# A change to a kernel

A Trainium2 kernel in raw Bass. Each change is traced through the code before it is run; then its result is given, and at the end why.

## The inputs

The reference program's inputs, by name, type and shape:

~~~text
L0_attn_x: float32 [8, 512, 128]
L0_attn_Wq: float32 [128, 128]
L0_attn_bq: float32 [128]
L0_attn_Wk: float32 [128, 128]
L0_attn_bk: float32 [128]
L0_attn_Wv: float32 [128, 128]
L0_attn_bv: float32 [128]
L0_attn_Wo: float32 [128, 128]
L0_attn_bo: float32 [128]
L0_ffn_W1: float32 [8, 128, 512]
L0_ffn_b1: float32 [8, 512]
L0_ffn_W2: float32 [8, 512, 128]
L0_ffn_b2: float32 [8, 128]
L0_ffn_Wr: float32 [128, 8]
L0_ffn_br: float32 [8]
L1_attn_Wq: float32 [128, 128]
L1_attn_Wk: float32 [128, 128]
L1_attn_Wv: float32 [128, 128]
L1_attn_Wo: float32 [128, 128]
L1_ffn_router_w: float32 [16, 128]
L1_ffn_router_b: float32 [16]
L1_ffn_w1: float32 [16, 128, 512]
L1_ffn_b1: float32 [16, 512]
L1_ffn_w2: float32 [16, 512, 128]
L1_ffn_b2: float32 [16, 128]
~~~

## The kernel

This version passes the check below. Parts that the changes do not touch are left out, as marked.

~~~python
from contextlib import ExitStack
import concourse.bass as bass
import numpy as np
from concourse import mybir
ALU = mybir.AluOpType
ACT = mybir.ActivationFunctionType
F32 = mybir.dt.float32
BF16 = mybir.dt.bfloat16
I32 = mybir.dt.int32
U32 = mybir.dt.uint32
AX_X = mybir.AxisListType.X
P = 128
D = 128
BATCHES, SEQ = 8, 512
TOKENS = BATCHES * SEQ
NT = TOKENS // P
GT = SEQ // P
NG = NT // GT
HEADS = 16
HD = D // HEADS
DFF = 512
# ... lines 22 to 26 left out
E1, S1 = 16, CAPACITY // P
# ... lines 28 to 31 left out
REGION = TOKENS + S0 * P
PADDING = float(2 ** 20)
SPARE = MOE[0]["tiles"] * S0 * P - PAIRS
ROW = D + 1
# ... lines 36 to 40 left out
QK_ROWS = PRODUCTS * HD
STACK = 96
M_ROW = QK_ROWS
HALF = 64
GROUPS = NG * 4
# ... lines 46 to 55 stand in the diff
PAIR = 2
BLOCKS = 20
FRONTS = 4
KNOWN = 5
# ... lines 60 to 62 left out
    at, out = 0, {}
# ... lines 64 to 102 left out
    at, out = 0, {}
# ... lines 104 to 107 left out
def build(nc, x_in, cst_in, w_in, ex0_in, ex1_in, out):
    CL, CN = constant_layout()
# ... lines 110 to 112 left out
    with ctx:
        def sb(name, shape, dt=F32):
            return ctx.enter_context(nc.sbuf_tensor(name, shape, dt))
        def sem(name):
            return ctx.enter_context(nc.semaphore(name))
        X = sb("X", [P, NT, D])
        CST = sb("CST", [P, CN])
        WT = sb("WT", [P, WN])
        BST = sb("BST", [P, NT, 6])
# ... lines 122 to 126 left out
        XT = sb("XT", [P, 2, SEQ])
        PS = ctx.enter_context(nc.psum_tensor("PS", [P, 8 * 512], F32))
        def bank(n, a=0, b=512):
            return PS[:, 512 * n + a:512 * n + b]
        def cst(name):
            a, n = CL[name]
            return CST[:, a:a + n]
        def wt(name):
            a, n = WL[name]
            return WT[:, a:a + n]
        ident = cst("ident")
# ... lines 138 to 156 left out
        cv = Carver()
# ... lines 158 to 160 left out
        WF = cv([GT, E1])
        OH = cv([2, GT, E1])
        PL = cv([2, GT, E1])
# ... lines 164 to 169 left out
        SLOT = cv([2, NT], U32)
        SEG = cv([E0 + NG * E0 + 1])
# ... lines 172 to 175 left out
        CNT = cv([E0], I32)
# ... lines 177 to 179 left out
        TAKEN = cv([E0])
        XRB = cv([2, 2, GT, ROW])
        RKB = cv([2, GT * E0])
        shared = cv.at
        XR = cv([2, NT, ROW])
        WE = cv([RING, WROW])
# ... lines 186 to 193 left out
        cv = Carver()
        cv.at = shared
        QS = cv([QK_RING, 4, SEQ], BF16)
        KS = cv([QK_RING, 4, SEQ], BF16)
        PT = cv([2, 4, GT, SEQ])
# ... lines 199 to 211 stand in the diff
        QT = cv([2, SEQ])
        QR = cv([2, SEQ])
        QP = cv([PARTS, 2, SEQ], BF16)
        cv = Carver()
        cv.at = behind
# ... lines 217 to 231 left out
        BUFS = [nc.dram_tensor("dispatched0", (E0 * REGION + SPARE, ROW), F32).ap(),
                nc.dram_tensor("dispatched1", (E1 * REGION, ROW), F32).ap(),
                nc.dram_tensor("dispatched2", (E1 * REGION, ROW), F32).ap()]
# ... lines 235 to 243 left out
        s_batch = [sem(f"batch_dispatched{u}") for u in range(2)]
        s_stats, s_rk = sem("batch_stats_ready"), sem("ranks_copied")
        s_lg, s_lgc = sem("logits_done"), sem("logits_copied")
# ... lines 247 to 263 left out
        s_proj, s_rope, s_rot = sem("projected"), sem("rope_read"), sem("qk_roped")
        s_hi, s_r1, s_mid, s_lo = sem("hi_part"), sem("rest1"), sem("mid_part"), sem("lo_part")
# ... lines 266 to 274 left out
        s_mid0, s_lo0 = sem("first_mid_half"), sem("first_lo_half")
        s_va, s_fill = sem("v_copied"), sem("stack_filled")
        s_st = [sem(f"stack_in{r}") for r in range(QK_RING)]
        s_hi_in = [sem(f"upper_stack_in{r}") for r in range(HI_RING)]
# ... lines 279 to 285 stand in the diff
        s_lq, s_lqe, s_lqf = sem("lin_q_done"), sem("lin_q_exp"), sem("lin_q_ready")
        s_lk, s_lke, s_lkf = sem("lin_kv_done"), sem("lin_k_exp"), sem("lin_k_ready")
        s_lv, s_kv, s_bd = sem("lin_v_ready"), sem("kv_done"), sem("kv_masked")
# ... lines 289 to 295 left out
        s_lmin, s_pl = sem("negative_part_ready"), sem("ranks_read")
# ... lines 297 to 372 left out
        def batch(n):
            return 0 <= n < NG
# ... lines 375 to 381 left out
            def many(self, *all_ins):
                for ins in all_ins:
                    ins.then_inc(self.s, 1)
                self.n += len(all_ins)
                self.eng.wait_ge(self.s, self.n)
        @block.sync
        def _(sp):
# ... lines 389 to 443 left out
                S, tiles, ex = m["S"], m["tiles"], ex_in[SUBLAYERS[L] == FFN1]
# ... lines 445 to 525 left out
            def attention(L):
# ... lines 527 to 535 stand in the diff
                        store_queries(b, n)
                        store_keys(b, n)
                for G in range(-1, GROUPS):
# ... lines 539 to 556 left out
        def _(pool):
# ... lines 558 to 570 left out
                S, tiles = m["S"], m["tiles"]
# ... lines 572 to 614 left out
            def linear(L):
# ... lines 616 to 632 left out
                for i in range(NG + 2):
# ... lines 634 to 638 left out
                        dispatch(i - 2, 1)
# ... lines 640 to 648 stand in the diff
                    pool.tensor_tensor(QP[:, 2], QR[:, :, :], QP[:, 1], ALU.subtract).then_inc(s_lo, 1)
                pool.wait_ge(s_fill, 2)
# ... lines 651 to 668 stand in the diff
                deviation(cols).then_inc(s_rs1, 1)
# ... lines 670 to 691 left out
            def route_rows(L, r):
# ... lines 693 to 698 left out
                for j in range(GT):
                    ins = pool.tensor_scalar(rows[:, 0, j, 0:D], X[:, t0 + j, :], MEAN[:, t0 + j:t0 + j + 1],
                                             RSTD[:, t0 + j:t0 + j + 1], ALU.subtract, ALU.mult)
# ... lines 702 to 711 stand in the diff
                m_ = MB[:, u].rearrange("p a b -> p (a b)")[:, 0:GT * E].rearrange("p (a b) -> p a b", a=GT)
                pool.wait_ge(s_mask, n)
                chain(pool.tensor_tensor(half[:, 0:2], m_[:, 0:2], m_[:, 2:4], ALU.add))
# ... lines 715 to 726 left out
                chain(pool.tensor_tensor(R1[:, 9:11, cols].unsqueeze(3), PL[:, :, :, 12:13], PL[:, :, :, 13:14],
                                         ALU.add))
# ... lines 729 to 740 stand in the diff
                elif kind == ATTN:
# ... lines 742 to 745 left out
        def _(act):
# ... lines 747 to 779 left out
                S, tiles = m["S"], m["tiles"]
# ... lines 781 to 849 left out
            def attention(L):
# ... lines 851 to 858 stand in the diff
                    act.wait_ge(s_r1, b)
                    act.activation(QP[:, 1], QR[:, :, :], ACT.Copy).then_inc(s_mid, 1)
                def batch_rows(r, n=7):
                    act.wait_ge(s_tr2, r + 1)
                    act.activation(XT[:, 1, :], bank(n), ACT.Copy).then_inc(s_xt2, 1)
                def ranks(r, n=7):
                    act.wait_ge(s_rank, NG * ffn_of(L + 1) + r + 1)
                    act.activation(RKB[:, r % 2, :], bank(n, 0, GT * E0), ACT.Copy).then_inc(s_rk, 1)
# ... lines 867 to 870 left out
                def last_rows():
                    rows = XRB[:, (NG - 1) % 2]
                    act.wait_ge(s_xs2, NG)
                    act.activation(rows[:, 1, :, 0:D], rows[:, 0, :, 0:D], ACT.Copy).then_inc(s_row, 1)
                def exp(G, j, k):
                    act.wait_ge(s_e, 16 * G + 4 * j + k + 1)
                    if k == 0 and j == 0 and G >= 2:
# ... lines 878 to 893 stand in the diff
                def step(G, j):
                    b, g = G // 4, G % 4
                    has_e = 0 <= G < GROUPS
                    if has_e:
# ... lines 898 to 905 stand in the diff
                        ranks(b - 3)
                    if j == 1 and G == GROUPS:
                        batch_rows(NG - 2, 0)
                    if j == 0 and G == GROUPS + 1:
                        ranks(NG - 2, 2)
                    if j == 2 and G == GROUPS + 2:
                        last_deviation()
                    if j == 3 and g == 2 and batch(b + 2):
# ... lines 914 to 922 stand in the diff
# ... lines 923 to 930 left out
            def linear(L):
# ... lines 932 to 945 left out
                def front_centre(b):
                    if b >= FRONTS:
                        act.wait_ge(s_l1t, b - 1)
                        centre(XS[:, b % 2], b, s_l1v, s_l1m, b + 1 - FRONTS)
                def front_scale(b):
                    if b >= FRONTS:
                        scale(XS[:, b % 2], b, s_l1m, s_l1d, s_l1x, b + 1 - FRONTS)
                    elif b >= 2:
                        front_single(b)
                def front_rows(b):
                    act.wait_ge(s_l1t, b + 1)
# ... lines 957 to 963 stand in the diff
                    if b >= 2:
                        act.wait_ge(s_lqf, b - 1)
                    act.activation(LQM[:, u], bank(1), ACT.Relu, scale=-1.0).then_inc(s_lmin, 1)
                    act.wait_ge(s_lk, b + 1)
                    if b >= 2:
# ... lines 969 to 974 stand in the diff
                def out_rows(b):
                    act.wait_ge(s_la, b + 1)
                    act.activation(LAT[:, b % 2], bank(7), ACT.Copy).then_inc(s_lat, 1)
                def batch_centre(r):
                    centre(XR[:, 0, r * GT:r * GT + GT], r, s_l2v, s_l2m, r + 1)
                def batch_scale(r):
                    scale(XR[:, 0, r * GT:r * GT + GT], r, s_l2m, s_l2d, s_l2x, r + 1)
                def batch_rows(r):
# ... lines 983 to 985 left out
                    act.activation(XT[:, 1, :], bank(0), ACT.Copy).then_inc(s_l2c, 1)
                def second_rows(r):
                    act.wait_ge(s_l2x, r + 1)
# ... lines 989 to 1013 stand in the diff
                elif kind == ATTN:
# ... lines 1015 to 1022 left out
        def _(pe):
            pe.wait_ge(s_cst, 16)
            def rank_tokens(out, b, E, n):
                pe.wait_ge(s_mask, n)
                m_ = MB[:, b % 2].rearrange("p a b -> p (a b)")[:, 0:GT * E]
                pe.matmul(out, before_bf[:, :], m_, start=True, stop=False)
                for j in range(GT - 1):
                    pe.matmul(out[:, E * (j + 1):E * GT].rearrange("p (a b) -> p a b", b=E), ones_bf[:, :],
                              m_[:, E * j:E * j + E].unsqueeze(1).to_broadcast((P, GT - 1 - j, E)),
                              start=False, stop=False)
                pe.matmul(out.rearrange("p (a b) -> p a b", b=E), ones_bf[:, :],
                          SUM[:, b, 0:E].unsqueeze(1).to_broadcast((P, GT, E)), start=False, stop=True)\
                  .then_inc(s_rank, 1)
# ... lines 1036 to 1049 left out
                def logits(b):
                    u = b % 2
                    pe.wait_ge(s_fc, b + 1)
                    if b >= 2:
                        pe.wait_ge(s_lgc, b - 1)
                    for j in range(GT):
                        mm = pe.matmul(bank(2 + u, E * j, E * j + E), XT[:, u, P * j:P * j + P], wr,
                                       start=True, stop=True)
                    mm.then_inc(s_lg, 1)
                def ranks(b):
                    rank_tokens(bank(4 + b % 2, 0, GT * E), b, E, b + 1)
# ... lines 1061 to 1077 left out
                E, S, tiles = m["E"], m["S"], m["tiles"]
# ... lines 1079 to 1181 left out
            def attention(L):
                def turn_front(b):
                    pe.wait_ge(s_xs, rows0(L) + b + 1)
                    for a in range(GT):
                        mm = pe.transpose(bank(7, P * a, P * a + P), XS[:, b % 2, a, :], ident)
                    mm.then_inc(s_tr, 1)
# ... lines 1188 to 1195 stand in the diff
                                       start=True, stop=True)
                    mm.then_inc(s_proj, 1)
# ... lines 1198 to 1204 left out
                def maxima(G, j, w):
                    n = 2 * j + w
                    head, a, r, z = n // GT, n % GT, G % QK_RING, G % HI_RING
                    if 8 * G + n >= 2:
                        pe.wait_ge(s_mr, 8 * G + n - 1)
                    pe.matmul(bank(2 * w), QS[0:HALF, r, head, P * a:P * a + P], KS[0:HALF, r, head, :],
                              start=True, stop=True)
# ... lines 1212 to 1241 stand in the diff
                def project(b):
                    pe.wait_ge(s_at, b + 1)
                    for a in range(GT):
                        mm = pe.matmul(bank(7, P * a, P * a + P), AT[:, P * a:P * a + P], wt("wo"),
                                       start=True, stop=True)
                    mm.then_inc(s_op, 1)
# ... lines 1248 to 1259 left out
                def route_ranks(r, n=7):
                    rank_tokens(bank(n, 0, GT * E0), r, E0, NG * fr + r + 1)
                def step(G, j, read):
                    b, g = G // 4, G % 4
# ... lines 1264 to 1270 stand in the diff
                        pe.wait_ge(s_mr, 8 * GROUPS)
                        turn_rows(NG - 2, 0)
                    if j == 2 and G == GROUPS:
# ... lines 1274 to 1276 left out
                    if j == 0 and G == GROUPS + 1:
# ... lines 1278 to 1284 stand in the diff
                    if j == 2 and g == 1 and batch(b - 2) and b - 2 != NG - 2:
                        pe.wait_ge(*read)
# ... lines 1287 to 1292 left out
                    if j == 1 and g == 2 and batch(b - 1):
                        pe.wait_ge(*read)
                        project(b - 1)
                        read = (s_od, b)
                    if j == 2 and g == 2 and batch(b + 2):
# ... lines 1298 to 1307 stand in the diff
                        H = G + AHEAD
                        if j == 0:
                            pe.wait_ge(s_st[H % QK_RING], LOADS * (H // QK_RING + 1))
# ... lines 1311 to 1331 stand in the diff
                        read = (s_rk, b - 1)
                    return read
# ... lines 1334 to 1337 left out
            def linear(L):
# ... lines 1339 to 1348 left out
                def queries(b):
                    pe.wait_ge(s_l1c, b + 1)
                    if b > 0:
                        pe.wait_ge(s_lqf, b)
                    pe.matmul(bank(1), wt("lq"), XT[:, 0, :], start=True, stop=True).then_inc(s_lq, 1)
                def keys_values(b):
                    if b > 0:
                        pe.wait_ge(s_lkf, b)
                    for j in range(GT):
                        mm = pe.matmul(PS[:, 1024 + 256 * j:1280 + 256 * j], XT[:, 0, P * j:P * j + P], wt("lkv"),
                                       start=True, stop=True)
                    mm.then_inc(s_lk, 1)
# ... lines 1361 to 1368 stand in the diff
                    mm.then_inc(s_kv, 1)
                def numerators(b):
                    pe.wait_ge(s_bd, b + 1)
# ... lines 1372 to 1385 left out
                def project(b):
                    pe.wait_ge(s_lat, b + 1)
                    for j in range(GT):
                        mm = pe.matmul(bank(7, P * j, P * j + P), LAT[:, b % 2, P * j:P * j + P], wt("lo"),
                                       start=True, stop=True)
                    mm.then_inc(s_lo2, 1)
# ... lines 1392 to 1397 left out
                def logits(r):
                    pe.wait_ge(s_l2c, r + 1)
                    if r + 1 < NG:
                        pe.wait_ge(s_bd, r + 2)
                    else:
                        pe.wait_ge(s_pl, NG + r)
                    for j in range(GT):
                        mm = pe.matmul(bank(4, E1 * j, E1 * j + E1), XT[:, 1, P * j:P * j + P], wt("r1"),
# ... lines 1406 to 1436 stand in the diff
                elif kind == ATTN:
# ... lines 1438 to 1441 left out
        def _(dve):
# ... lines 1443 to 1526 left out
            def normalise(L, i, u, *waits):
                for s, n in waits:
                    dve.wait_ge(s, n)
                for j in range(GT):
                    t = i * (2 * GT) + (GT * u + j)
                    ins = dve.tensor_scalar(XS[:, u, j, :], X[:, bass.ds(t, 1), :].rearrange("p a b -> p (a b)"),
# ... lines 1533 to 1557 stand in the diff
                    chain.n += 1
# ... lines 1559 to 1563 left out
                chain(dve.tensor_tensor_scan(SW[:, 2, 0:n + 1], cst("ones")[:, 0:n + 1], SW[:, 1, 0:n + 1], 0.0,
                                             ALU.mult, ALU.add))
# ... lines 1566 to 1623 left out
                dve.tensor_copy(before_bf[:, :], cst("before"))
                chain(dve.tensor_copy(ones_bf[:, :], cst("ones")))
# ... lines 1626 to 1646 left out
            def moe(L):
                f = ffn_of(L)
                m, T0 = moe_of(f), TILES0[ffn_of(L)]
                E, S, tiles = m["E"], m["S"], m["tiles"]
# ... lines 1651 to 1724 left out
                for c in range(1, last_step(L) + 1 if carries(L) else tiles + 1):
# ... lines 1726 to 1745 left out
                    if prepares(L):
# ... lines 1747 to 1749 left out
                        if c == FIRST + 1:
                            dve.wait_ge(s_st1, 1)
# ... lines 1752 to 1762 stand in the diff
# ... lines 1763 to 1797 left out
            def attention(L):
# ... lines 1799 to 1802 left out
                def norm_front(b):
                    normalise(L, b // 2, b % 2, (s_rs1, b))
                def maxima(G, j, w):
# ... lines 1806 to 1808 left out
                    dve.tensor_reduce(MX[:, G % 2, head:4:2, a],
                                      PS[:, 1024 * w:1024 * w + 1024].rearrange("p (a b) -> p a b", a=2),
                                      AX_X, ALU.max).then_inc(s_mr, 1)
# ... lines 1812 to 1834 stand in the diff
# ... lines 1835 to 1865 left out
# ... lines 1866 to 1876 stand in the diff
                        if b == NG:
                            last_rows()
                    if j == 2 and G == GROUPS:
                        for part in range(2):
# ... lines 1881 to 1892 stand in the diff
                        negmax(G + AHEAD)
                    if j == 1 and g == 0 and batch(b + 2) and b + 2 >= NG - 2:
                        combine_front(b + 2, 0)
                    if j == 3 and g == 1 and batch(b - 2) and b - 2 != NG - 2:
# ... lines 1897 to 1903 stand in the diff
                dve.wait_ge(s_od, NG)
            def linear(L):
# ... lines 1906 to 1914 left out
                def features(b):
                    u = b % 2
                    dve.wait_ge(s_lqe, b + 1)
                    if b >= 2:
                        dve.wait_ge(s_ln, b - 1)
                    dve.scalar_tensor_tensor(out=LQF[:, u], in0=bank(1), scalar=1.0, in1=LQE[:, u],
                                             op0=ALU.add, op1=ALU.max).then_inc(s_lqf, 1)
                    dve.wait_ge(s_lke, b + 1)
                    if b >= 2:
                        dve.wait_ge(s_kv, b - 1)
                    dve.scalar_tensor_tensor(out=LKF[:, u],
                                             in0=PS[:, 1024:2048].rearrange("p (a b) -> p a b", a=GT)[:, :, 0:D],
                                             scalar=1.0, in1=LKE[:, u], op0=ALU.add, op1=ALU.max).then_inc(s_lkf, 1)
# ... lines 1928 to 1949 left out
                def choose(r):
# ... lines 1951 to 1953 left out
                    if r == NG - 1:
# ... lines 1955 to 1963 stand in the diff
                        gather(f - 1, i + 2, 1)
# ... lines 1965 to 1976 stand in the diff
                elif kind == ATTN:
# ... lines 1978 to 1980 left out
# ... lines 1981 to 1986 stand in the diff
    from concourse.bass_utils import run_bass_kernel_spmd as _run
    a = {k: np.asarray(v) for k, v in inputs.items()}
    turned = (np.arange(D) // HD) * HD + (np.arange(D) + HD // 2) % HD
# ... lines 1990 to 2028 left out
~~~

## The check

Each version is built for the chip and then run in the instruction-level simulator with its race detector on. The run must end, and the outputs must be finite and agree with the reference within bounds. A version can fail by a data race, a semaphore race, a deadlock, NaN or inf, wrong values, a read of memory that it has not written, or a refusal by the build. The simulator fills memory that was never written with NaN and refuses most reads of bytes that still belong to an earlier tile.

## Change 1, to the kernel above

~~~diff
--- before.py
+++ after.py
@@ -46,10 +46,13 @@
 QK_RING = 4
 HI_RING = 3
 AHEAD = 2
-V_RING = 3
+V_RING = 2
+VCOLS = 2 * (HD + 1)
+VPAIR = 3 * (HD + 1)
 EARLY = 8
 LATE = 16
 XCHUNKS = NG
+LRANK = 192
 ROUTER = E0 + GT * E0
 RING = 4
 XRING = 8
@@ -199,13 +202,12 @@
         assert cv.at >= behind
         QH = cv([HI_RING, 2, SEQ], BF16)
         KH = cv([HI_RING, 2, SEQ], BF16)
-        VA = cv([V_RING * GT, HEADS, HD + 1])
+        VA = cv([V_RING * GT, 2, 4, VPAIR])
         MX = cv([2, 4, GT])
-        NMB = cv([4 * GT], BF16)
-        NMF = cv([2, 4 * GT])
-        NMT = cv([P], BF16)
+        NMB = cv([2, 4 * GT], BF16)
+        NMT = cv([8 * GT], BF16)
         OT = cv([SEQ])
-        RD = cv([GT, 4])
+        RD = cv([GT, 4, 2])
         AO = cv([GT, D])
         AT = cv([SEQ])
         QF = cv([2, SEQ])
@@ -279,7 +281,7 @@
         s_nmi = [sem(f"max_rows_in{r}") for r in range(QK_RING)]
         s_e, s_exp = sem("scores_done"), sem("exp_done")
         s_m, s_mr = sem("max_scores_done"), sem("max_done")
-        s_nmf, s_nmp, s_nmt = sem("negmax_ready"), sem("negmax_transposed"), sem("negmax_copied")
+        s_nmt = sem("negmax_turned")
         s_av, s_ot = sem("av_done"), sem("av_copied")
         s_tp, s_td = sem("av_transposed"), sem("av_normalised")
         s_ap, s_at, s_op, s_od = sem("ao_transposed"), sem("at_copied"), sem("wo_done"), sem("residual_done")
@@ -527,9 +529,9 @@
                 def max_rows(G):
                     r = G % QK_RING
                     sp.wait_ge(s_nmt, G + 1)
-                    for k in range(2):
-                        sp.dma_start(QS[M_ROW + k:M_ROW + k + 1, r].rearrange("o h (a t) -> o (h a) t", t=P),
-                                     NMT[16 * k:16 * k + 16, :]).then_inc(s_nmi[r], 16)
+                    rows = QS[M_ROW:M_ROW + 2, r].rearrange("o h (a t) -> o (h a) t", t=P)
+                    for n in range(BLOCKS32):
+                        sp.dma_start(rows[:, :, 32 * n:32 * n + 32], NMT[32 * n:32 * n + 32, :]).then_inc(s_nmi[r], 16)
                 def store(b):
                     sp.wait_ge(s_lo, b)
                     for n in range(PARTS):
@@ -640,9 +642,14 @@
                     if batch(i):
                         deviation_of(i, s_l2v, s_l2d, i + 1)
             def attention(L):
-                def rotate(b):
-                    pool.wait_ge(s_rope, 4 * b + 4)
-                    pool.tensor_tensor(QF[:, :, :], QF[:, :, :], QT[:, :, :], ALU.add).then_inc(s_rot, 1)
+                def rotate(b, w):
+                    rc, rs = cst("rope_c"), cst("rope_s")
+                    pool.wait_ge(s_rope, 2 * b + w + 3)
+                    chain.many(pool.tensor_tensor(QT[0:HALF, w, :], QF[HALF:P, w, :], rs[HALF:P, :], ALU.mult),
+                               pool.tensor_tensor(QT[HALF:P, w, :], QF[0:HALF, w, :], rs[0:HALF, :], ALU.mult))
+                    chain(pool.tensor_tensor(QF[:, w, :], QF[:, w, :], rc, ALU.mult))
+                    pool.tensor_tensor(QF[:, w, :], QF[:, w, :], QT[:, w, :], ALU.subtract).then_inc(s_rot, 1)
+                def split(b):
                     pool.wait_ge(s_hi, b)
                     pool.tensor_tensor(QR[:, :, :], QF[:, :, :], QP[:, 0], ALU.subtract).then_inc(s_r1, 1)
                     pool.wait_ge(s_mid, b)
@@ -651,18 +658,29 @@
                 pool.wait_ge(s_st1, 1)
                 chain(pool.memset(SUM[:, 0], 0.0))
                 for b in range(-EARLY // 4, NG + 1):
+                    turned = batch(b + 1) and b + 1 > 0
                     if batch(b - 4):
-                        route_send(L + 1, b - 4, 16 * (b - 1) + 6)
+                        route_slots(L + 1, b - 4)
+                        route_send(b - 4, 0, 7, 16 * (b - 1) + 6)
+                    if turned:
+                        rotate(b + 1, 0)
+                    if batch(b - 4):
+                        route_send(b - 4, 7, 8, 16 * (b - 1) + 6)
+                    if batch(b + 2) and 1 < b + 2 < NG - 2:
+                        deviations(b + 2)
+                    if turned:
+                        rotate(b + 1, 1)
+                        split(b + 1)
                     if batch(b - 2):
                         route_rows(L + 1, b - 2)
-                    if batch(b + 1) and b + 1 > 0:
-                        rotate(b + 1)
-                    if batch(b + 2) and b + 2 > 1:
+                    if batch(b + 2) and b + 2 >= NG - 2:
                         deviations(b + 2)
-                route_send(L + 1, NG - 3)
-                route_send(L + 1, NG - 2)
+                for r in (NG - 3, NG - 2):
+                    route_slots(L + 1, r)
+                    route_send(r, 0, 8)
                 route_tags(L + 1, NG - 1)
-                route_send(L + 1, NG - 1)
+                route_slots(L + 1, NG - 1)
+                route_send(NG - 1, 0, 8)
             def deviations(b):
                 cols = slice(b * GT, b * GT + GT)
                 pool.wait_ge(s_st1, b + 1)
@@ -702,10 +720,9 @@
                 ins.then_inc(s_xs2, 1)
                 pool.wait_ge(s_xs2, r + 1)
                 pool.tensor_copy(rows[:, 1, :, 0:D], rows[:, 0, :, 0:D]).then_inc(s_row, 1)
-            def route_send(L, r, step=None):
+            def route_slots(L, r):
                 f, u, t0, E = ffn_of(L), r % 2, r * GT, E0
                 cols = slice(t0, t0 + GT)
-                rows = XRB[:, u]
                 w = RKB[:, u, :].rearrange("p (a b) -> p a b", a=GT)
                 half = PL[:, 0, :, 0:E]
                 n = NG * f + r + 1
@@ -729,12 +746,14 @@
                 pool.tensor_copy(SLOT[:, :, cols], R1[:, 9:11, cols]).then_inc(s_slot, 1)
                 pool.wait_ge(s_slot, n)
                 pool.wait_ge(s_row, n)
-                for j in range(GT):
-                    for k in range(2):
-                        if step is not None:
-                            pool.wait_ge(s_mr, min(2 * (step + 2 * j + k) + 8 * AHEAD, 8 * GROUPS))
-                        pool.indirect_dma_start(BUFS[0], bass.IndirectOffsetOnAxis(ap=SLOT[:, k, t0 + j:t0 + j + 1], axis=0),
-                                                rows[:, k, j, :], None).then_inc(s_batch[u], 16)
+            def route_send(r, first, end, step=None):
+                u, t0 = r % 2, r * GT
+                for i in range(first, end):
+                    j, k = i // 2, i % 2
+                    if step is not None:
+                        pool.wait_ge(s_mr, min(2 * (step + i) + 8 * AHEAD, 8 * GROUPS))
+                    pool.indirect_dma_start(BUFS[0], bass.IndirectOffsetOnAxis(ap=SLOT[:, k, t0 + j:t0 + j + 1], axis=0),
+                                            XRB[:, u, k, j, :], None).then_inc(s_batch[u], 16)
             for L, kind in enumerate(SUBLAYERS):
                 if kind in (FFN0, FFN1):
                     moe(L)
@@ -851,8 +870,15 @@
                 def front_rows(b):
                     act.wait_ge(s_tr, rows0(L) + b + 1)
                     act.activation(XT[:, 0, :], bank(7), ACT.Copy).then_inc(s_xt, 1)
+                def rope_in(b, w):
+                    act.wait_ge(s_proj, 3 * b + w + 3)
+                    if w == 0 and b == 1:
+                        act.wait_ge(s_lo0, 2)
+                    if w == 0 and b > 1:
+                        act.wait_ge(s_lo, b - 1)
+                    act.activation(QF[:, w, :], bank(7), ACT.Identity, bias=wt(("bq", "bk")[w])).then_inc(s_rope, 1)
                 def high_part(b):
-                    act.wait_ge(s_rot, b)
+                    act.wait_ge(s_rot, 2 * b)
                     act.wait_ge(s_qd, STORES * b)
                     act.activation(QP[:, 0], QF[:, :, :], ACT.Copy).then_inc(s_hi, 1)
                 def middle_part(b):
@@ -878,16 +904,11 @@
                         act.wait_ge(s_av, G - 1)
                     act.activation(PT[:, G % 2, j, k, :], bank(4 + k % 2),
                                    ACT.Exp, scale=float(1.0 / np.sqrt(HD))).then_inc(s_exp, 1)
-                def values(G):
-                    act.wait_ge(s_av, G + 1)
-                    if G > 0:
-                        act.wait_ge(s_tp, G)
+                def values(q):
+                    act.wait_ge(s_av, 2 * q + 2)
+                    if q > 0:
+                        act.wait_ge(s_tp, q)
                     act.activation(OT[:, :], bank(6), ACT.Copy).then_inc(s_ot, 1)
-                def negmax(G):
-                    act.wait_ge(s_nmp, G + 1)
-                    if G > 0:
-                        act.wait_ge(s_nmi[(G - 1) % QK_RING], 32 * ((G - 1) // QK_RING + 1))
-                    act.activation(NMT[0:32, :], bank(7, 0, P)[0:32, :], ACT.Copy).then_inc(s_nmt, 1)
                 def out_rows(b):
                     act.wait_ge(s_ap, b + 1)
                     act.activation(AT[:, :], bank(7), ACT.Copy).then_inc(s_at, 1)
@@ -898,8 +919,8 @@
                         exp(G, j, 0)
                     if j == 0 and g == 2 and batch(b - 1):
                         out_rows(b - 1)
-                    if j == 1 and 0 <= G + 1 < GROUPS:
-                        negmax(G + 1)
+                    if j == 0 and g == 3 and batch(b + 2):
+                        rope_in(b + 2, 0)
                     if has_e:
                         exp(G, j, 1)
                     if j == 0 and g == 0 and batch(b - 3) and b - 3 != NG - 2:
@@ -914,9 +935,12 @@
                         front_rows(b + 2)
                     if has_e:
                         exp(G, j, 2)
+                    if j == 2 and g == 3 and batch(b + 2):
+                        rope_in(b + 2, 1)
+                    if has_e:
                         exp(G, j, 3)
-                    if j == 3 and 0 <= G - 1 < GROUPS:
-                        values(G - 1)
+                    if j == 3 and 0 <= G - 1 < GROUPS and G % 2 == 0:
+                        values(G // 2 - 1)
                     if j == 2 and g == 1 and batch(b - 2) and b - 2 != NG - 2:
                         batch_rows(b - 2)
                         if b - 2 == NG - 1:
@@ -957,7 +981,7 @@
                     if b > 0:
                         act.wait_ge(s_lk, b)
                     act.activation(XT[:, 0, :], bank(0), ACT.Copy).then_inc(s_l1c, 1)
-                def features(b):
+                def negative_parts(b):
                     u = b % 2
                     kv = PS[:, 1024:2048].rearrange("p (a b) -> p a b", a=GT)
                     act.wait_ge(s_lq, b + 1)
@@ -969,6 +993,8 @@
                         act.wait_ge(s_kv, b - 1)
                     act.activation(LV[:, u, :, 0:D], kv[:, :, D:2 * D], ACT.Copy).then_inc(s_lv, 1)
                     act.activation(LKM[:, u], kv[:, :, 0:D], ACT.Relu, scale=-1.0).then_inc(s_lmin, 1)
+                def exps(b):
+                    u = b % 2
                     act.wait_ge(s_lmin, 2 * b + 2)
                     act.activation(LQE[:, u], LQM[:, u], ACT.Exp, scale=-1.0).then_inc(s_lqe, 1)
                     act.activation(LKE[:, u], LKM[:, u], ACT.Exp, scale=-1.0).then_inc(s_lke, 1)
@@ -989,25 +1015,30 @@
                     act.activation(XR[:, 1, r * GT:r * GT + GT, 0:D], XR[:, 0, r * GT:r * GT + GT, 0:D], ACT.Copy)\
                        .then_inc(s_row, 1)
                 front_rows(0)
-                features(0)
+                negative_parts(0)
+                exps(0)
                 front_rows(1)
                 for i in range(NG + 1):
                     if batch(i - 1):
+                        batch_centre(i - 1)
+                    if batch(i + 1):
+                        negative_parts(i + 1)
+                    if batch(i - 1):
                         batch_scale(i - 1)
                     if batch(i + 1):
-                        features(i + 1)
+                        exps(i + 1)
                     if batch(i - 1):
                         batch_rows(i - 1)
+                    if batch(i + 2):
+                        front_centre(i + 2)
                     if batch(i):
                         out_rows(i)
+                    if batch(i + 2):
+                        front_scale(i + 2)
                     if batch(i - 1):
                         second_rows(i - 1)
                     if batch(i + 2):
-                        front_centre(i + 2)
-                        front_scale(i + 2)
                         front_rows(i + 2)
-                    if batch(i):
-                        batch_centre(i)
             for L, kind in enumerate(SUBLAYERS):
                 if kind in (FFN0, FFN1):
                     moe(L)
@@ -1188,8 +1219,7 @@
                 def project_front(b, n):
                     if n == 0:
                         pe.wait_ge(s_xt, rows0(L) + b + 1)
-                    pe.matmul(bank(7), wt(("wq", "wqr", "wk", "wkr")[n]), XT[:, 0, :], start=True, stop=True)\
-                      .then_inc(s_proj, 1)
+                    pe.matmul(bank(7), wt(("wq", "wk")[n]), XT[:, 0, :], start=True, stop=True).then_inc(s_proj, 1)
                 def values_front(b):
                     for a in range(GT):
                         mm = pe.matmul(bank(7, P * a, P * a + P), XT[:, 0, P * a:P * a + P], wt("wv"),
@@ -1212,30 +1242,28 @@
                     pe.matmul(bank(2 * w + 1), QH[HALF:P, z, head, P * a:P * a + P], KH[HALF:P, z, head, :],
                               start=True, stop=True).then_inc(s_m, 1)
                 def weigh(G, k):
+                    q, o = G // 2, G % 2
                     if k == 0:
                         pe.wait_ge(s_exp, 16 * G + 16)
-                        if G > 0:
-                            pe.wait_ge(s_ot, G)
-                        else:
+                        if G == 0:
                             pe.wait_ge(s_av0, 1)
+                        elif o == 0:
+                            pe.wait_ge(s_ot, q)
                         if G % 4 == 0:
                             pe.wait_ge(s_va, G // 4 + 1)
                     for j in range(4):
-                        mm = pe.matmul(bank(6)[32 * j:32 * j + HD + 1, :], VA[:, G // 4 % V_RING * GT + k, G % 4 * 4 + j, :],
-                                       PT[:, G % 2, j, k, :], start=(k == 0), stop=(k == GT - 1))
+                        mm = pe.matmul(bank(6)[32 * j:32 * j + VCOLS, :],
+                                       VA[:, G // 4 % V_RING * GT + k, q % 2, j, (HD + 1) * o:(HD + 1) * o + VCOLS],
+                                       PT[:, G % 2, j, k, :], start=(o == 0 and k == 0), stop=(o == 1 and k == GT - 1))
                     if k == GT - 1:
                         mm.then_inc(s_av, 1)
-                def negmax(G):
-                    pe.wait_ge(s_nmf, G + 1)
-                    pe.transpose(bank(7, 0, P)[0:32, :], NMF.rearrange("p a b -> p (a b)"), ident)\
-                        .then_inc(s_nmp, 1)
-                def turn_values(G):
-                    pe.wait_ge(s_ot, G + 1)
+                def turn_values(q):
+                    pe.wait_ge(s_ot, q + 1)
                     for a in range(GT):
                         mm = pe.transpose(bank(7, P * a, P * a + P), OT[:, P * a:P * a + P], ident)
                     mm.then_inc(s_tp, 1)
                 def turn_out(b):
-                    pe.wait_ge(s_td, 4 * b + 4)
+                    pe.wait_ge(s_td, 2 * b + 2)
                     for a in range(GT):
                         mm = pe.transpose(bank(7, P * a, P * a + P), AO[:, a, :], ident)
                     mm.then_inc(s_ap, 1)
@@ -1264,7 +1292,7 @@
                     has_e, has_m, has_w = 0 <= G < GROUPS, 0 <= G + AHEAD < GROUPS, 0 <= G - 1 < GROUPS
                     if has_e:
                         if j == 0:
-                            pe.wait_ge(s_nmi[G % QK_RING], 32 * (G // QK_RING + 1))
+                            pe.wait_ge(s_nmi[G % QK_RING], 16 * BLOCKS32 * (G // QK_RING + 1))
                         scores(G, j, 0)
                         scores(G, j, 1)
                     if j == 0 and G == GROUPS:
@@ -1278,7 +1306,7 @@
                         route_ranks(NG - 2, 2)
                     if has_e:
                         scores(G, j, 2)
-                    if j == 1 and g == 0 and batch(b + 1) and b + 1 > 0:
+                    if j == 0 and g == 1 and batch(b + 1) and b + 1 > 0:
                         pe.wait_ge(*read)
                         values_front(b + 1)
                         read = (s_va, b + 2)
@@ -1298,10 +1326,10 @@
                         pe.wait_ge(*read)
                         turn_front(b + 2)
                         read = (s_xt, rows0(L) + b + 3)
-                    if j > 0 and g == 3 and batch(b + 2):
+                    if j == 2 and g == 3 and batch(b + 2):
                         pe.wait_ge(*read)
-                        project_front(b + 2, j)
-                        read = (s_rope, 4 * (b + 2) + j + 1)
+                        project_front(b + 2, 1)
+                        read = (s_rope, 2 * (b + 2) + 4)
                     if has_e:
                         scores(G, j, 3)
                     if has_m:
@@ -1311,21 +1339,17 @@
                             pe.wait_ge(s_hi_in[H % HI_RING], LOADS * (H // HI_RING + 1))
                         maxima(H, j, 0)
                         maxima(H, j, 1)
-                    if j == 0 and 0 <= G + 1 < GROUPS:
+                    if j == 1 and 0 <= G - 2 < GROUPS and G % 2 == 1:
                         pe.wait_ge(*read)
-                        negmax(G + 1)
-                        read = (s_nmt, G + 2)
-                    if j == 1 and 0 <= G - 2 < GROUPS:
-                        pe.wait_ge(*read)
-                        turn_values(G - 2)
-                        read = (s_td, G - 1)
+                        turn_values((G - 2) // 2)
+                        read = (s_td, (G - 2) // 2 + 1)
                     if j == 3 and g == 1 and batch(b - 1):
                         pe.wait_ge(*read)
                         turn_out(b - 1)
                         read = (s_at, b)
                     if j == 3 and g == 2 and batch(b + 2):
                         project_front(b + 2, 0)
-                        read = (s_rope, 4 * (b + 2) + 1)
+                        read = (s_rope, 2 * (b + 2) + 3)
                     if j == 3 and g == 3 and batch(b - 2) and b - 2 != NG - 2:
                         pe.wait_ge(*read)
                         route_ranks(b - 2)
@@ -1361,8 +1385,10 @@
                 def sums(b):
                     pe.wait_ge(s_lkf, b + 1)
                     pe.wait_ge(s_lv, b + 1)
+                    if b == 1:
+                        pe.wait_ge(s_bd, 1)
                     if b >= 2:
-                        pe.wait_ge(s_pl, NG + b - 1)
+                        pe.wait_ge(s_lgc, NG * f + b - 1)
                     for j in range(GT):
                         mm = pe.matmul(bank(4, 0, D + 1), LKF[:, b % 2, j, :], LV[:, b % 2, j, :],
                                        start=(j == 0), stop=(j == GT - 1))
@@ -1406,31 +1432,31 @@
                                        start=True, stop=True)
                     mm.then_inc(s_lg, 1)
                 def ranks(r):
-                    rank_tokens(bank(4, 0, GT * E1), r, E1, NG * f + r + 1)
+                    rank_tokens(bank(4, LRANK, LRANK + GT * E1), r, E1, NG * f + r + 1)
                 turn_front(0)
                 queries(0)
                 keys_values(0)
                 turn_front(1)
+                sums(0)
+                queries(1)
+                keys_values(1)
                 for i in range(NG + 1):
-                    if batch(i):
-                        sums(i)
-                    if batch(i + 1):
-                        queries(i + 1)
-                        keys_values(i + 1)
                     if batch(i):
                         numerators(i)
                     if batch(i - 1):
                         turn_rows(i - 1)
+                        logits(i - 1)
                     if batch(i):
                         turn_out(i)
+                        project(i)
+                    if batch(i + 1):
+                        sums(i + 1)
                     if batch(i - 1):
-                        logits(i - 1)
-                    if batch(i):
-                        project(i)
+                        ranks(i - 1)
                     if batch(i + 2):
                         turn_front(i + 2)
-                    if batch(i - 1):
-                        ranks(i - 1)
+                        queries(i + 2)
+                        keys_values(i + 2)
             for L, kind in enumerate(SUBLAYERS):
                 if kind in (FFN0, FFN1):
                     moe(L)
@@ -1533,25 +1559,24 @@
                                             MEAN[:, bass.ds(t, 1)], RSTD[:, bass.ds(t, 1)],
                                             ALU.subtract, ALU.mult)
                 ins.then_inc(s_xs, 1)
-            def rope(b, n):
+            def first_rope(n):
                 rc, rs = cst("rope_c"), cst("rope_s")
-                dve.wait_ge(s_proj, 5 * b + n + 1)
-                if n == 0 and b == 1:
-                    dve.wait_ge(s_lo0, 2)
-                if n == 0 and b > 1:
-                    dve.wait_ge(s_lo, b - 1)
+                dve.wait_ge(s_proj, n + 1)
                 to, bias, turn = ((QF, "bq", rc), (QT, "bqr", rs), (QF, "bk", rc), (QT, "bkr", rs))[n]
-                dve.scalar_tensor_tensor(out=to[:, n // 2, :], in0=bank(7 if b else 5 + n % 2 * 2), scalar=wt(bias), in1=turn,
+                dve.scalar_tensor_tensor(out=to[:, n // 2, :], in0=bank(5 + n % 2 * 2), scalar=wt(bias), in1=turn,
                                          op0=ALU.add, op1=ALU.mult).then_inc(s_rope, 1)
             def values_front(b):
                 t0 = b % V_RING * GT
-                dve.wait_ge(s_proj, 5 * b + 5)
+                dve.wait_ge(s_proj, 3 * b + 5)
                 if b >= V_RING:
                     dve.wait_ge(s_av, 4 * (b - V_RING) + 4)
-                dve.tensor_tensor(VA[:, t0:t0 + GT, :, 0:HD],
-                                  bank(7 if b else 5).rearrange("p (t h d) -> p t h d", t=GT, h=HEADS),
-                                  wt("bv").rearrange("p (h d) -> p h d", h=HEADS).unsqueeze(1)
-                                  .to_broadcast((P, GT, HEADS, HD)), ALU.add).then_inc(s_va, 1)
+                for o in range(2):
+                    ins = dve.tensor_tensor(
+                        VA[:, t0:t0 + GT, :, :, VCOLS * o:VCOLS * o + HD],
+                        bank(7 if b else 5).rearrange("p (t q o j d) -> p t q o j d", t=GT, q=2, o=2, j=4)[:, :, :, o],
+                        wt("bv").rearrange("p (q o j d) -> p q o j d", q=2, o=2, j=4)[:, :, o].unsqueeze(1)
+                        .to_broadcast((P, GT, 2, 4, HD)), ALU.add)
+                ins.then_inc(s_va, 1)
             def ceilings(counts, n):
                 for part in (SEG[:, E0 + n:E0 + n + 1], SW[:, 1, n:n + 1]):
                     dve.memset(part, 0.0).then_inc(s_dve, 1)
@@ -1752,11 +1777,11 @@
                             chain.many(*[dve.bn_aggr(LN[:, 0:10:9, t], BST[:, t, :]) for t in range(GT)])
                             inverse_deviation(0, s_d0)
                         if c == FIRST + 4:
-                            rope(0, 0)
-                            rope(0, 1)
+                            first_rope(0)
+                            first_rope(1)
                         if c == FIRST + 5:
-                            rope(0, 2)
-                            rope(0, 3)
+                            first_rope(2)
+                            first_rope(3)
                             first_add(0)
                         if c == FIRST + 6:
                             values_front(0)
@@ -1812,23 +1837,24 @@
                 def negmax(G):
                     mx = MX[:, G % 2].rearrange("p a b -> p (a b)")
                     dve.wait_ge(s_mr, 8 * G + 8)
+                    chain(dve.tensor_scalar(NMB[:, 0, :], mx, -1.0, None, ALU.mult))
+                    chain(dve.scalar_tensor_tensor(out=NMB[:, 1, :], in0=mx, scalar=-1.0, in1=NMB[:, 0, :],
+                                                   op0=ALU.mult, op1=ALU.subtract))
                     if G > 0:
-                        dve.wait_ge(s_nmp, G)
-                    chain(dve.tensor_scalar(NMB[:, :], mx, -1.0, None, ALU.mult))
-                    chain(dve.tensor_copy(NMF[:, 0, :], NMB[:, :]))
-                    dve.scalar_tensor_tensor(out=NMF[:, 1, :], in0=mx, scalar=-1.0, in1=NMB[:, :],
-                                             op0=ALU.mult, op1=ALU.subtract).then_inc(s_nmf, 1)
-                def normalised(G):
-                    gg = G % 4
-                    sums = bank(7).rearrange("p (a h r) -> p a h r", a=GT, h=4)
-                    dve.wait_ge(s_tp, G + 1)
-                    chain(dve.reciprocal(RD[:, :, :], sums[:, :, :, HD]))
-                    if gg == 0 and G >= 4:
-                        dve.wait_ge(s_ap, G // 4)
-                    dve.tensor_tensor(AO.rearrange("p a (h d) -> p a h d", h=HEADS)[:, :, 4 * gg:4 * gg + 4, :],
-                                      sums[:, :, :, 0:HD],
-                                      RD.unsqueeze(3).to_broadcast((P, GT, 4, HD)), ALU.mult)\
-                       .then_inc(s_td, 1)
+                        dve.wait_ge(s_nmi[(G - 1) % QK_RING], 16 * BLOCKS32 * ((G - 1) // QK_RING + 1))
+                    dve.transpose(NMT[:, :], NMB.rearrange("p k c -> p (k c)")).then_inc(s_nmt, 1)
+                def normalised(q):
+                    sums = bank(7).rearrange("p (a j w) -> p a j w", a=GT, j=4)[:, :, :, 0:VCOLS]\
+                                  .rearrange("p a j (o r) -> p a j o r", o=2)
+                    heads = AO.rearrange("p a (q o j d) -> p a j q o d", q=2, o=2, j=4)[:, :, :, q % 2]
+                    dve.wait_ge(s_tp, q + 1)
+                    chain(dve.reciprocal(RD[:, :, :, :], sums[:, :, :, :, HD]))
+                    if q % 2 == 0 and q >= 2:
+                        dve.wait_ge(s_ap, q // 2)
+                    for o in range(2):
+                        ins = dve.tensor_tensor(heads[:, :, :, o], sums[:, :, :, o, 0:HD],
+                                                RD[:, :, :, o].unsqueeze(3).to_broadcast((P, GT, 4, HD)), ALU.mult)
+                    ins.then_inc(s_td, 1)
                 def residual(b):
                     dve.wait_ge(s_op, b + 1)
                     xb = X[:, b * GT:b * GT + GT, :]
@@ -1866,11 +1892,13 @@
                 def step(G, j):
                     b, g = G // 4, G % 4
                     has_m = 0 <= G + AHEAD < GROUPS
-                    if j == 1 and g == 0 and batch(b + 1) and b + 1 > 0:
+                    if j == 1 and g == 1 and batch(b + 1) and b + 1 > 0:
                         values_front(b + 1)
                     if j == 1 and g == 1 and batch(b + 2) and b + 2 >= NG - 2:
                         combine_front(b + 2, 1)
-                    if j == 3 and g == 1 and batch(b + 2):
+                    if j == 2 and g == 0 and batch(b + 2) and b + 2 < NG - 2:
+                        norm_front(b + 2)
+                    if j == 3 and g == 1 and batch(b + 2) and b + 2 >= NG - 2:
                         norm_front(b + 2)
                     if j == 1 and g == 2 and batch(b - 1):
                         residual(b - 1)
@@ -1881,12 +1909,10 @@
                             choose(NG - 2, part, 1)
                     if j == 2 and g == 2 and batch(b - 2) and b - 2 != NG - 2:
                         choose(b - 2, 1)
-                    if g == 3 and batch(b + 2):
-                        rope(b + 2, j)
                     if has_m:
                         maxima(G + AHEAD, j, 0)
-                    if j == 1 and 0 <= G - 2 < GROUPS:
-                        normalised(G - 2)
+                    if j == 1 and 0 <= G - 2 < GROUPS and G % 2 == 1:
+                        normalised((G - 2) // 2)
                     if has_m:
                         maxima(G + AHEAD, j, 1)
                     if j == 3 and has_m:
@@ -1897,7 +1923,9 @@
                         choose(b - 2, 0)
                 dve.wait_ge(s_yc, TILES0[ffn_of(L)])
                 dve.memset(bank(6), 0.0).then_inc(s_av0, 1)
-                chain(dve.memset(VA[:, :, :, HD:HD + 1], 1.0))
+                ones = VA.rearrange("p t q j c -> p (t q j) c")
+                chain.many(dve.memset(ones[:, :, HD + 1:VCOLS], 0.0),
+                           dve.memset(ones[:, :, HD:VPAIR:VCOLS], 1.0))
                 for G in range(4 - EARLY, GROUPS + LATE):
                     for j in range(4):
                         step(G, j)
@@ -1955,9 +1983,9 @@
                         add_chosen(r, E, n).then_inc(s_sum1, 1)
                     else:
                         chain(add_chosen(r, E, n))
+                features(0)
                 for i in range(NG + 1):
                     if batch(i):
-                        features(i)
                         by_head(i)
                     if batch(i + 2) and i + 2 >= FRONTS:
                         gather(f - 1, i + 2, 0)
@@ -1965,12 +1993,14 @@
                         lin_moments(i + 2, s_l1v)
                     if batch(i):
                         divide(i)
+                    if batch(i + 1):
+                        features(i + 1)
                     if batch(i - 1):
                         choose(i - 1)
                     if batch(i):
                         residual(i)
                     if batch(i - 1):
-                        place(i - 1, E, bank(4, 0, GT * E), NG * f + i)
+                        place(i - 1, E, bank(4, LRANK, LRANK + GT * E), NG * f + i)
             for L, kind in enumerate(SUBLAYERS):
                 if kind in (FFN0, FFN1):
                     moe(L)
@@ -1981,6 +2011,7 @@
 CLEARED = 16 * (E1 + SPARE // (S0 * P))
 STORES = 16 * 2 * PARTS
 LOADS = 16 * 2
+BLOCKS32 = P // 32
 def kernel(**inputs):
     import concourse.bacc as _bacc
     from concourse import mybir as _mybir
~~~

### Trace

1. The hunks in order.
- Constants: V_RING 3 to 2; VCOLS = 18, VPAIR = 27, LRANK = 192.
- Buffers: VA becomes [8, 2, 4, 27]; NMB [2, 16], NMT [32], RD [4, 4, 2]; NMF goes.
- Semaphores: s_nmf and s_nmp go.
- SP: max_rows makes four DMAs from 32-partition blocks.
- Pool: rotate per w with its own rope products; split; route_send divided into slots and sends; loop reordered.
- ACT: rope_in, values per pair, negmax gone; linear order changed.
- PE: two projections instead of four; weigh accumulates pairs; bank 7 order; linear order, bank 4 ranks at column 192.
- DVE: first_rope, values_front, negmax by transpose, normalised per pair, norm_front earlier, linear order.
- Module: BLOCKS32 = 4.

2. VA space and layout. Old size is 12·16·9 = 1728 words; new is 8·2·4·27 = 1728, so no growth. Columns 9 to 17 are zeroed and `HD:VPAIR:VCOLS` sets columns 8 and 26 to one. Values go to 0:8 and 18:26. For o = 0 weigh reads 0:18 (values, one, nine zeros); for o = 1 it reads 9:27 (nine zeros, values, one). All 27 columns are written. Head index is 8·(q%2) + 4·o + j, which equals the old 4·(G%4) + j.

3. Does pair accumulation in bank 6 lose a sum? `start=(o == 0 and k == 0)` runs once per quadrant 32j, because each j writes its own 32-partition quadrant. The Trainium skill states that first_mm clears bits over bank times quadrants written, so the four groups are independent. G = 0 starts, G = 1 adds, s_av reaches 2, and values(0) waits 2. G = 2 waits s_ot 1. Partitions 18 to 31 of each quadrant hold `dve.memset(bank(6), 0.0)`, so OT is fully defined.

4. V_RING = 2: values_front(2) overwrites batch 0 and waits s_av 4, that is groups 0 to 3. It stands at G = 5, j = 1; weigh(3) is PE work of step 4. Batch 7 waits s_av 24 at G = 25. No circular wait arises.

5. Operand dimensions in values_front: four free dims t, q, j, d. Output strides 216, 108, 27, 1 merge to two dims; PSUM strides 128, 64, 8, 1 merge to (t q),(j d); the bias has t at 0, q at 64 and (j d), so three. The three-pattern layout takes 3-D operands, and each fits once adjacent dims merge. normalised has a, j, d: three as written.

6. Max rows. NMB holds 32 columns, k·16 + (h a). The skill gives the DVE transpose as 32×32 blocks, so NMT[32n + i, c] is NMB[32n + c, i]. The destination `rows[:, :, 32n:32n+32]` is [2, 16, 32] against [32, 32], in the same element order, with partitions in dim 0 on both sides. The old pair was [1, 16, 128] against [16, 128]; how the builder matches 2·16 with 32 is not printed.

7. Counts of s_nmi: four DMAs of 16 give 64; PE waits 64·(G//4 + 1). negmax(G) waits the full 64 for G−1 before overwriting NMT. Rewriting NMB follows `dve.wait_ge(s_mr, 8 * G + 8)`, whose increments come from reductions queued behind the previous transpose on DVE. QS rows of slot H%4 are rewritten after maxima(H), which PE issues behind scores(H−2) and thus scores(H−4).

8. Rope counts. Batch 0 leaves s_proj 5 and s_rope 4. Batch 1: rope_in waits 6 and 7, values_front waits 8; rotate waits s_rope 5 and 6. Batch 7: 24, 25, 26 and 17, 18. high_part waits 2b; batch 1 has two s_rot increments. All agree.

9. Rope arithmetic: previously QF·rc + turned·rs. The new lower half is QF_lo·rc − QF_hi·rs_hi and the upper QF_hi·rc − QF_lo·rs_lo. This equals the old result if rows are halves-first and rs is opposite in sign between halves. The subtraction fits that; the host layout is left out.

10. Rope hazards on Pool. The skill warns that Pool instructions are no barrier between cores. The products read QF across halves; `chain.many` waits both before `QF*rc` overwrites QF. Each later step is chained, and split waits s_hi, which follows s_rot. Inputs of each product share start partition 64 or 0. The QF overwrite in rope_in waits s_lo b−1, or s_lo0 for b = 1.

11. Bank 7 order around g = 3: project 0 at g 2, j 3 sets read (s_rope, 2(b+2)+3); turn_values at j 1 waits it; project 1 at j 2 waits s_td; ranks at j 3 wait s_rope. At g = 1, values_front at j 0, turn_values at j 1 waits s_va, turn_out at j 3 waits read. ACT serves rope_in at j 0 and j 2, DVE values_front before normalised at j 1. No loop closes.

12. Pool order against norm_front. At G = 4b, j 2 DVE waits s_rs1 b+2 for b ≤ 3; there batch(b−4) is false, so no send precedes it. Rotate(b+1, 0) needs rope_in at G = 4b−1, already past. For b = 4 the old position g 1, j 3 remains, behind sends needing s_mr 32b+10 = 138, reached at G = 4b−1. split and then route_rows(b−2) precede turn_rows at g 1; high_part's place in ACT's step is left out, though maxima of batch b+1 at G = 4b+2 need the stores by then.

13. Early norm_front writes XS[b%2], last read by turn_front(b). DVE has waited s_proj for values_front(b) at G = 4b−3, after that transpose on PE. This holds.

14. Linear, bank 4. Writers: sums 0:129, logits 0:64, ranks 192:256. Can PE ranks(i−1) collide with DVE reading sums(i+1)? by_head(i+1) comes an iteration after place(i−1), which needs those ranks. logits(i−1) waits s_bd i+1, an increment behind place(i−2) if by_head makes it, as its place in the loop suggests. sums(i+1) waits s_lgc NG·f+i, logits of i−1 copied; s_lgc's increment in choose is not printed. sums(1) waits s_bd 1.

15. Linear waits for i = 0, 4, 8. DVE features(i+1) needs exps(i+1), which ACT issues before batch_rows(i−1); PE has given queries(i+1) at the end of i−1. sums(i+1) needs features(i+1), placed after divide(i), which needs only numerators(i). out_rows(i) follows front_centre(i+2), fed by lin_moments before divide(i). At i = 8 only r = 7 work remains, and batch_centre(7) runs there. Bank 0: turn_front(i+2) follows logits(i−1), which waited s_l2c.

16. Weighing: no printed line fails. The unseen points include s_lgc's base, the host layout for the half swap, and the DMA shape match. The riskiest new access is the cross-half QF product on Pool, closed by `chain.many`; next is bank 4 sharing, closed by the s_lgc and s_bd waits. The forecast is a pass.

Verdict before the run: it passes the check (chance of passing: 77 in 100).

### Result

The version failed with a data race.

~~~text
RaceCondition: Serialization hazard (Pool instruction with Q7 core 4 reading SBUF partitions 64-79 then Pool instruction with Q7 core 0 reading SBUF partitions 64-79): the earlier instruction completes at semaphore $155 >= 128 and engine Pool has only waited for $155 >= 96 when the current instruction issues; two Q7 cores both reading, or both writing, the same 16 SBUF partitions at the same time can corrupt data and hang the Pool engine (seen on trn2 hardware). Make the Pool engine wait for the earlier instruction's completion before it issues the current one.
Earlier instruction:
I-4568 :  PL DMACopy out=[dt.float32@expert_out_set:[[128, 10752], [1, 128]]] in=[dt.float32@arena_set+24254:[[39740, 128], [1, 128]], dt.uint32@arena_set+26433:[[39740, 128], [1, 1]], R[Pool_last_index_4566]] queue=qPoolDynamic mode=Copy oob_is_err=True cce_op=AluOpType.bypass single_packet=False ant_dge_precooked=False  update:S[y_scattered1]+=16
Current instruction:
I-4637 :  PL TensorTensor wait:S[rope_read]>=5 out=[dt.float32@arena_set+36086:[[39740, 64], [1, 512]]] in=[dt.float32@arena_set+2578422:[[39740, 64], [1, 512]], dt.float32@CST_set+114343:[[1767, 64], [1, 512]]] op=AluOpType.mult  update:S[pool_step]++1
~~~

## Trying a fix

The current instruction waits `rope_read` >= 5, 2·1+0+3, so it is the first product of `rotate(1, 0)`. Its operands `QF[HALF:P, w, :]` and `rs[HALF:P, :]` start at partition 64, so core 0 reads 64-79. In the earlier scatter, which updates `y_scattered1`, core 4 reads 64-79; it completes at $155 >= 128 and Pool has waited for 96. `chain.many` orders only what follows it. The second product, which writes `QT[HALF:P]`, and `rotate` behind the `route_send` DMAs carry the same shift. Waits would have to cover every in-flight Pool reader, with bases that are not printed. Better is a repair with no shifted Pool operand: ACT, which has no Q7 cores, fills `QT` half-swapped from `bank(7)`, and Pool works on matching partitions with the old aligned `rs` product and ADD.

~~~diff
--- before.py
+++ after.py
@@ -646,8 +646,7 @@
                     rc, rs = cst("rope_c"), cst("rope_s")
                     pool.wait_ge(s_rope, 2 * b + w + 3)
-                    chain.many(pool.tensor_tensor(QT[0:HALF, w, :], QF[HALF:P, w, :], rs[HALF:P, :], ALU.mult),
-                               pool.tensor_tensor(QT[HALF:P, w, :], QF[0:HALF, w, :], rs[0:HALF, :], ALU.mult))
-                    chain(pool.tensor_tensor(QF[:, w, :], QF[:, w, :], rc, ALU.mult))
-                    pool.tensor_tensor(QF[:, w, :], QF[:, w, :], QT[:, w, :], ALU.subtract).then_inc(s_rot, 1)
+                    chain.many(pool.tensor_tensor(QT[:, w, :], QT[:, w, :], rs, ALU.mult),
+                               pool.tensor_tensor(QF[:, w, :], QF[:, w, :], rc, ALU.mult))
+                    pool.tensor_tensor(QF[:, w, :], QF[:, w, :], QT[:, w, :], ALU.add).then_inc(s_rot, 1)
                 def split(b):
                     pool.wait_ge(s_hi, b)
@@ -877,5 +876,8 @@
                     if w == 0 and b > 1:
                         act.wait_ge(s_lo, b - 1)
-                    act.activation(QF[:, w, :], bank(7), ACT.Identity, bias=wt(("bq", "bk")[w])).then_inc(s_rope, 1)
+                    bias = wt(("bq", "bk")[w])
+                    act.activation(QT[0:HALF, w, :], bank(7)[HALF:P, :], ACT.Identity, bias=bias[HALF:P, :])
+                    act.activation(QT[HALF:P, w, :], bank(7)[0:HALF, :], ACT.Identity, bias=bias[0:HALF, :])
+                    act.activation(QF[:, w, :], bank(7), ACT.Identity, bias=bias).then_inc(s_rope, 1)
                 def high_part(b):
                     act.wait_ge(s_rot, 2 * b)
~~~

Every Pool operand in `rotate` now starts at partition 0, so core k meets only its own partitions. `s_rope` keeps one increment, on the last of three ACT instructions, so its counts and the release of `bank(7)` hold. The `s_lo` and `s_lo0` waits stand before the `QT` writes, and no space is added. What remains is the unseen row layout, on which the half swap already rested, and a later fault that this stop hid. A pass is more likely than not. Chance of passing: 77 in 100.

The patched version passed the check.

The run confirms that `rotate` on whole operands, with the half swap filled by ACT, passes the check; the patched version was not run on a chip. The patch cures the fault, since core k meets only its own partitions there. It gives up the swap on Pool: ACT runs three activations per `rope_in` instead of one, and `bank(7)` is released only after the third. Neither hunk was tested alone. No other shifted Pool operand shows in the printed lines.

## Why change 1 failed

The rule comes from the message: two Q7 cores must not both read, or both write, the same 16 partitions unless Pool has waited for the earlier instruction's completion. Cores count from the operand's start. The Trainium skill's GPSIMD page supports the premise: consecutive Pool instructions are no barrier between cores.

Before the change the only rope work in `rotate` was one ADD on whole operands from partition 0, and the products ran on DVE. The hazard is real on trn2, so a chip is exposed; corruption or a hang in this kernel was not run.

The trace in hindsight. Step 10 went wrong. It quoted the page's warning but tested only data order: "`chain.many` waits both before `QF*rc` overwrites QF", and took "Inputs of each product share start partition 64 or 0" as harmless. It did not map the cores from the operand's start, and never looked at earlier Pool work. Step 16 then named this access as the riskiest and closed it with the same line, so its "no printed line fails" was false.

The printed loop showed the pattern: at b = 4, `route_send(b - 4, 0, 7, 16 * (b - 1) + 6)` issues seven scatters with 128-partition operands, then `rotate(b + 1, 0)` follows with no printed Pool wait on `s_batch` between them. Those are likely hazards of the same kind; the message names an earlier pair.

Step 9 left the sign of `rs` between the halves to the unseen host layout. The patched version uses the aligned `rs` and ADD of the kernel before the change, so it no longer rests on that sign, only on the half swap.

The counts in steps 7, 8 and 12 hold on recount.

To carry over. When a change gives a Pool instruction an operand with another start partition, map its Q7 cores from that start. Then check the Pool instructions before and after it, DMAs included, for a different core that also reads the partitions it reads, or also writes those it writes. Each such pair needs, between the two, a Pool wait for the completion of the earlier one or an explicit Pool drain. A wait placed after the new instruction does not cover the pairs with earlier ones.
